# A change to a kernel

A Trainium2 kernel in raw Bass. Each change is traced through the code before it is run; then its result is given, and at the end why.

## The inputs

From the reference program:

~~~python
kernel_name = 'mk_cond_seq_d1_seqx_r4_b6d1be'
_drawn_inputs = setup_inputs
def setup_inputs(seed: int=0):
    np.random.seed(seed)
    _w = jnp.asarray
    def _rec_inputs():
        import jax
        import jax.numpy as jnp
        _rk = jax.random.key(seed)
        x = -1.528e-05 + 0.9999 * jax.random.normal(jax.random.fold_in(_rk, 1), (64, 64, 512), jnp.float32)
        _lenS = 64 - jax.random.randint(jax.random.fold_in(_rk, 7), (64,), 0, max(1, 64 // 4) + 1, jnp.int32)
        _lenS2 = 64 - jax.random.randint(jax.random.fold_in(_rk, 8), (64,), 0, max(1, 64 // 4) + 1, jnp.int32)
        itok_B_1_2 = jax.random.randint(jax.random.fold_in(_rk, 11), (64,), 1, 3, jnp.int32)
        return (x, itok_B_1_2)
    x, itok_B_1_2 = _rec_inputs()
    def _L0_cond_setup():
        import jax, jax.numpy as jnp
        import numpy as np
        B, S, H = (8, 512, 512)
        BN = 256
        E = 3
        LN_EPS = 1e-05
        key = jax.random.key(seed)
        ks = jax.random.split(key, 8)
        stream = jax.random.randint(ks[0], (B,), 0, E, dtype=jnp.int32)
        hidden_states = jax.random.normal(ks[1], (B, S, H), dtype=jnp.float32)
        W_down = jax.random.normal(ks[2], (E, H, BN), dtype=jnp.float32) * 0.02
        b_down = jnp.zeros((E, BN), dtype=jnp.float32)
        W_up = jax.random.normal(ks[3], (E, BN, H), dtype=jnp.float32) * 0.02
        b_up = jnp.zeros((E, H), dtype=jnp.float32)
        ln_w = jnp.ones((E, H), dtype=jnp.float32)
        ln_b = jnp.zeros((E, H), dtype=jnp.float32)
        return {'stream': stream, 'hidden_states': hidden_states, 'W_down': W_down, 'b_down': b_down, 'W_up': W_up, 'b_up': b_up, 'ln_w': ln_w, 'ln_b': ln_b}
    _L0_cond_all = _L0_cond_setup()
    _L0_cond_in = {k: v for k, v in _L0_cond_all.items() if k in ('W_down', 'b_down', 'W_up', 'b_up', 'ln_w', 'ln_b')}
    del _L0_cond_all
    return {'x': x, 'itok_B_1_2': itok_B_1_2, 'L0_cond_W_down': _L0_cond_in['W_down'], 'L0_cond_b_down': _L0_cond_in['b_down'], 'L0_cond_W_up': _L0_cond_in['W_up'], 'L0_cond_b_up': _L0_cond_in['b_up'], 'L0_cond_ln_w': _L0_cond_in['ln_w'], 'L0_cond_ln_b': _L0_cond_in['ln_b']}
def setup_inputs(seed=0):
    import zlib
    import numpy as np
    out = dict(_drawn_inputs(seed))
    spreads = {'L0_cond_b_down': (0.0, 0.413),
     'L0_cond_b_up': (0.0, 0.1),
     'L0_cond_ln_w': (1.0, 0.2),
     'L0_cond_ln_b': (0.0, 0.1)}
    factors = {}
    for name, (base, spread) in spreads.items():
        noise = np.random.default_rng([zlib.crc32(name.encode()), seed]).standard_normal(out[name].shape)
        drawn = base * np.exp(spread * noise) if base else spread * noise
        out[name] = jnp.asarray(drawn.astype(out[name].dtype))
    for name, factor in factors.items():
        out[name] = (out[name] * factor).astype(out[name].dtype)
    return out
~~~

## The kernel

This version passes the check below. Lines that stand in the diff are not repeated here, as marked.

~~~python
from contextlib import ExitStack
import numpy as np
import concourse.bass as bass
from concourse import mybir
P = 128
F32 = mybir.dt.float32
F32R = mybir.dt.float32r
I32 = mybir.dt.int32
ALU = mybir.AluOpType
ACT = mybir.ActivationFunctionType
SEQS, SEQ, H = 64, 64, 512
E, BN = 3, 256
EPS = 1e-5
PER_TILE = P // SEQ
TILES = SEQS // PER_TILE + (E - 1) // 2
SLOTS = TILES * PER_TILE
HC, BC = H // P, BN // P
# ... lines 18 to 27 stand in the diff
C_ALL = C_DUMP + SLOTS
T_LOAD = 0
T_STORE = SLOTS
# ... lines 31 to 43 stand in the diff
    for t in range(first, RING * loop[0]):
        step(t, t % RING, t // RING, registers(t, 1), 0)
    with eng.Fori(loop[0], loop[1]) as r:
        regs = registers(r * RING, RING)
        for k in range(RING):
            step(r * RING + k, k, r, regs, k)
    for t in range(RING * loop[1], last + 1):
# ... lines 51 to 57 stand in the diff
        def ps(name):
# ... lines 59 to 74 stand in the diff
        xs = [sb(f"x{k}", [P, H]) for k in range(RING)]
        xT_hi = [sb(f"xT_hi{k}", [P, H], F32R) for k in range(2)]
        xT_lo = [sb(f"xT_lo{k}", [P, H], F32R) for k in range(2)]
        xb = [sb(f"xb{k}", [P, H]) for k in range(RING)]
        g = [sb(f"g{k}", [P, BN]) for k in range(2)]
        gT_hi = [sb(f"gT_hi{k}", [P, BN], F32R) for k in range(2)]
# ... lines 81 to 102 stand in the diff
        gT_ps = [ps(f"gT_ps{k}") for k in range(2)]
        y_ps = [ps(f"y_ps{k}") for k in range(2)]
# ... lines 105 to 110 stand in the diff
        bu_in = sem("bu_in")
        ln_in = sem("ln_in")
        x_in = [sem(f"x_in{k}") for k in range(RING)]
# ... lines 114 to 128 stand in the diff
        xT_lo_ready = sem("xT_lo_ready")
        h_ready = sem("h_ready")
        g_ready = sem("g_ready")
        gT_ready = sem("gT_ready")
        gT_hi_ready = sem("gT_hi_ready")
        gT_lo_ready = sem("gT_lo_ready")
# ... lines 135 to 147 stand in the diff
            _, regs = nc.values_load_multi_w_load_instructions(
                table[0:1, bass.ds(column, n)], engines=[eng.engine], min_val=0, max_val=high,
                skip_runtime_bounds_check_because="the table's entries come from clamped experts and their ranks")
# ... lines 151 to 158 stand in the diff
                          res[k][s * SEQ:(s + 1) * SEQ, :]).then_inc(stored[k], 16)
# ... lines 160 to 172 stand in the diff
                                 x[bass.ds(seqs[s], 1)].rearrange("a s h -> (a s) h")).then_inc(x_in[k], 16)
            first = entries(sp, T_LOAD, RING * PER_TILE, SEQS - 1)
            load(0, first[0 * PER_TILE:])
            for e in range(E):
# ... lines 177 to 187 stand in the diff
                    loads = entries(sp, (t + RING) * PER_TILE + T_LOAD, n * PER_TILE, SEQS - 1)
                if held(t, LAG, TILES - 1 + LAG):
                    stores = entries(sp, t - LAG + T_STORE, n, OUT_SEQS - 1)
                return loads, stores
            def step(t, k, r, regs, i):
                loads, stores = regs
                if held(t, 0, TILES - 1 - RING):
                    sp.wait_ge(xT_ready, t + 1)
# ... lines 196 to 202 stand in the diff
                sp.wait_ge(stored[k], 16 * PER_TILE * len(range(k, TILES, RING)))
        @block.tensor
# ... lines 205 to 226 stand in the diff
            def wu_of(w, c, off):
# ... lines 228 to 237 stand in the diff
                    last = pe.matmul(acc, lo[:, c * P:(c + 1) * P], wd_of(c, 0, off), start=False,
                                     stop=(c == HC - 1))
                last.then_inc(h_ready, 1)
# ... lines 241 to 247 stand in the diff
                pe.wait_ge(gT_hi_ready, t + 1)
                if held(t, 2):
                    pe.wait_ge(sum_ready, t - 1)
                for c in range(BC):
                    pe.matmul(acc, hi[:, c * P:(c + 1) * P], wu_of(wu_hi, c, off), start=(c == 0), stop=False)
                    pe.matmul(acc, hi[:, c * P:(c + 1) * P], wu_of(wu_lo, c, off), start=False, stop=False)
                pe.wait_ge(gT_lo_ready, t + 1)
                for c in range(BC):
                    last = pe.matmul(acc, lo[:, c * P:(c + 1) * P], wu_of(wu_hi, c, off), start=False,
# ... lines 257 to 266 stand in the diff
            def step(t, k, r, regs, i):
                if held(t, 0, TILES - 2):
                    transpose_x(t + 1, (k + 1) % RING, r + (k + 1) // RING)
# ... lines 270 to 276 stand in the diff
                if held(t, 0, TILES - 2):
                    down(t + 1, (k + 1) % RING, regs[i + 2])
            steps(pe, registers, step, 0, TILES, (1, TILES // RING))
        @block.scalar
# ... lines 281 to 311 stand in the diff
                    act.wait_ge(stored[k], r * (16 * PER_TILE))
                act.activation(res[k][:], ys[k][:], ACT.Identity, bias=shift[k][:],
                               scale=rstd[k][:]).then_inc(norm_ready, 1)
            split_x(0, 0)
            for e in range(E):
                act.wait_ge(wu_in[e], 16)
                high(wu_hi[:, :, e], wu_raw[:, e]).then_inc(wu_hi_ready, 1)
            def registers(t, n):
                if held(t, LAG, TILES - 1 + LAG):
                    return entries(act, t - LAG + T_STORE + TILES, n, OUT_SEQS - 1)
            def step(t, k, r, regs, i):
                if held(t, 0, TILES - 1):
# ... lines 324 to 337 stand in the diff
        def _(dve):
            done = [0]
            def then(ins):
# ... lines 341 to 400 stand in the diff
            def residual(t, k):
                dve.wait_ge(y_ready, t + 1)
# ... lines 403 to 426 stand in the diff
                if held(t, 1, TILES):
                    residual(t - 1, (k - 1) % RING)
# ... lines 429 to 454 stand in the diff
                if held(t, RING):
                    pool.wait_ge(norm_ready, t - RING + 1)
                pool.tensor_tensor(rstd[k][:], var_eps[k][:], minus_half[:], ALU.pow).then_inc(rstd_ready, 1)
            def scale(t, k, off):
                pool.wait_ge(norm_ready, t + 1)
                pool.tensor_tensor(res[k][:], res[k][:], lnw_all[:, bass.ds(off, H)], ALU.mult).then_inc(scaled, 1)
            def offset(t, k, off):
# ... lines 462 to 476 stand in the diff
    import concourse.bacc as bacc
    from concourse.bass_utils import run_bass_kernel_spmd
# ... lines 479 to 484 stand in the diff
    build(nc, *args, out)
    r = run_bass_kernel_spmd(nc, [arrays], core_ids=[0])
    return r.results[0]["out"][:SEQS]
~~~

## The check

Each version is built for the chip and then run in the instruction-level simulator with its race detector on. The run must end, and the outputs must be finite and agree with the reference within bounds. A version can fail by a data race, a semaphore race, a deadlock, NaN or inf, wrong values, a read of memory that it has not written, or a refusal by the build. The simulator fills memory that was never written with NaN and refuses most reads of bytes that still belong to an earlier tile.

## Change 1, to the kernel above

~~~diff
--- before.py
+++ after.py
@@ -18,10 +18,9 @@
 RING = 4
 DUMP = SEQS
 OUT_SEQS = SEQS + E + 1
-C_IDENT = 0
-C_SLOT = C_IDENT + P
-C_EXPERT = C_SLOT + SLOTS
-C_BEFORE = C_EXPERT + E
+C_SLOT = 0
+C_STEP = C_SLOT + SLOTS
+C_BEFORE = C_STEP + E + 1
 C_ONES = C_BEFORE + SEQS
 C_SEQ = C_ONES + SEQS
 C_DUMP = C_SEQ + 1
@@ -31,13 +30,12 @@
 T_OFF = 2 * SLOTS + 1
 T_ALL = T_OFF + TILES + 2
 def constants():
-    c = np.zeros((P, C_ALL), np.float32)
-    c[:, C_IDENT:C_IDENT + P] = np.eye(P)
+    c = np.zeros((SEQS, C_ALL), np.float32)
     c[:, C_SLOT:C_SLOT + SLOTS] = np.arange(SLOTS)
-    c[:, C_EXPERT:C_EXPERT + E] = np.arange(E)
-    c[:SEQS, C_BEFORE:C_BEFORE + SEQS] = np.triu(np.ones((SEQS, SEQS)), 1)
+    c[:, C_STEP:C_STEP + E + 1] = [-1e30, *range(1, E), 1e30]
+    c[:, C_BEFORE:C_BEFORE + SEQS] = np.triu(np.ones((SEQS, SEQS)), 1)
     c[:, C_ONES:C_ONES + SEQS] = 1
-    c[:, C_SEQ] = np.arange(P)
+    c[:, C_SEQ] = np.arange(SEQS)
     c[:, C_DUMP:C_DUMP + SLOTS] = DUMP + E * (1 - np.arange(SLOTS) % 2)
     return c
 def steps(eng, registers, step, first, last, loop):
@@ -51,7 +49,7 @@
         step(t, t % RING, t // RING, registers(t, 1), 0)
 def held(t, low=0, high=10**9):
     return not isinstance(t, int) or low <= t <= high
-def build(nc, x, stream, w_down, b_down, w_up, b_up, ln_w, ln_b, const, out):
+def build(nc, x, stream, w_down, b_down, w_up, b_up, ln_w, ln_b, const, identity, out):
     with ExitStack() as ctx:
         def sb(name, shape, dt=F32):
             return ctx.enter_context(nc.sbuf_tensor(name, shape, dt))
@@ -59,16 +57,14 @@
             return ctx.enter_context(nc.psum_tensor(name, [P, 512], F32))
         def sem(name):
             return ctx.enter_context(nc.semaphore(name))
-        cst = sb("cst", [P, C_ALL])
-        ident = cst[:, C_IDENT:C_IDENT + P]
+        cst = sb("cst", [SEQS, C_ALL])
+        ident = sb("ident", [P, P])
         wd_raw = sb("wd_raw", [P, E, HC, BN])
         wu_raw = sb("wu_raw", [P, E, BC, H])
         wd = sb("wd", [P, HC, E, 2 * BN], F32R)
         wu_hi = sb("wu_hi", [P, BC, E, H], F32R)
         wu_lo = sb("wu_lo", [P, BC, E, H], F32R)
-        bd_raw = sb("bd_raw", [64, E * BN])
-        bd_parts = sb("bd_parts", [P, E * H], F32R)
-        bd_ones = sb("bd_ones", [P, P], F32R)
+        bd_all = sb("bd_all", [P, E, H])
         bu_all = sb("bu_all", [P, E * H])
         lnw_all = sb("lnw_all", [P, E * H])
         lnb_all = sb("lnb_all", [P, E * H])
@@ -81,22 +77,26 @@
         gT_lo = [sb(f"gT_lo{k}", [P, BN], F32R) for k in range(2)]
         ys = [sb(f"y{k}", [P, H]) for k in range(RING)]
         res = [sb(f"res{k}", [P, H]) for k in range(RING)]
-        bn6 = [sb(f"bn6{k}", [P, 6]) for k in range(RING)]
-        mv = [sb(f"mv{k}", [P, 2]) for k in range(RING)]
+        hb = [sb(f"hb{k}", [P, BN]) for k in range(2)]
+        row_sum = [sb(f"row_sum{k}", [P, 1]) for k in range(RING)]
+        minus_mean = [sb(f"minus_mean{k}", [P, 1]) for k in range(RING)]
+        square = sb("square", [P, H])
+        square_sum = [sb(f"square_sum{k}", [P, 1]) for k in range(RING)]
+        warm = sb("warm", [P, 1])
         var_eps = [sb(f"var_eps{k}", [P, 1]) for k in range(RING)]
         rstd = [sb(f"rstd{k}", [P, 1]) for k in range(RING)]
         shift = [sb(f"shift{k}", [P, 1]) for k in range(RING)]
         minus_half = sb("minus_half", [P, 1])
         s_idx = sb("s_idx", [SEQS, 1], I32)
-        s_e = sb("s_e", [SEQS, 4])
+        s_wrap = sb("s_wrap", [SEQS, 1], I32)
+        s_ge = sb("s_ge", [SEQS, E + 1])
         s_hot = sb("s_hot", [SEQS, E])
+        s_up_i = sb("s_up_i", [SEQS, E], I32)
         s_pad_i = sb("s_pad_i", [SEQS, E], I32)
-        s_pad = sb("s_pad", [SEQS, E])
-        s_base = sb("s_base", [SEQS, E])
-        s_pos = sb("s_pos", [SEQS, 2 + E])
+        s_prod = sb("s_prod", [SEQS, 2 * E])
+        s_pos = sb("s_pos", [SEQS, 2])
         s_place = sb("s_place", [SEQS, SLOTS])
-        s_val = sb("s_val", [SEQS, 3])
-        s_row = sb("s_row", [1, 4, SLOTS])
+        s_row = sb("s_row", [1, 3, SLOTS])
         table = sb("table", [1, T_ALL], I32)
         xT_ps = [ps(f"xT_ps{k}") for k in range(2)]
         h_ps = [ps(f"h_ps{k}") for k in range(2)]
@@ -105,6 +105,7 @@
         rank_ps, slot_ps = h_ps[0], h_ps[1]
         stream_in = sem("stream_in")
         const_in = sem("const_in")
+        ident_in = sem("ident_in")
         wd_in = [sem(f"wd_in{e}") for e in range(E)]
         wu_in = [sem(f"wu_in{e}") for e in range(E)]
         bd_in = sem("bd_in")
@@ -114,15 +115,16 @@
         stored = [sem(f"stored{k}") for k in range(RING)]
         sorting = sem("sorting")
         ranked = sem("ranked")
-        table_ready = sem("table_ready")
-        zeroed = sem("zeroed")
-        ones_ready = sem("ones_ready")
-        bd_split = sem("bd_split")
-        bd_ready = sem("bd_ready")
+        loads_ready = sem("loads_ready")
+        offsets_ready = sem("offsets_ready")
+        stores_ready = sem("stores_ready")
         wd_hi_ready = sem("wd_hi_ready")
         wd_lo_ready = sem("wd_lo_ready")
         wu_hi_ready = sem("wu_hi_ready")
         wu_lo_ready = sem("wu_lo_ready")
+        wu_lo_ready_pool = sem("wu_lo_ready_pool")
+        wd_lo_ready_pool = sem("wd_lo_ready_pool")
+        warmed = sem("warmed")
         half_ready = sem("half_ready")
         xT_ready = sem("xT_ready")
         xT_hi_ready = sem("xT_hi_ready")
@@ -135,13 +137,16 @@
         y_ready = sem("y_ready")
         xb_ready = sem("xb_ready")
         sum_ready = sem("sum_ready")
-        bn_ready = sem("bn_ready")
-        mv_ready = sem("mv_ready")
+        hb_ready = sem("hb_ready")
+        mean_ready = sem("mean_ready")
+        squares_ready = sem("squares_ready")
         eps_added = sem("eps_added")
         rstd_ready = sem("rstd_ready")
         shift_ready = sem("shift_ready")
         norm_ready = sem("norm_ready")
         scaled = sem("scaled")
+        scaled_dve = sem("scaled_dve")
+        res_ready_dve = sem("res_ready_dve")
         res_ready = sem("res_ready")
         block = ctx.enter_context(nc.Block())
         def entries(eng, column, n, high):
@@ -151,8 +156,14 @@
             return regs
         def offsets(eng, t, n):
             return entries(eng, t + T_OFF, n, (E - 1) * H)
-        def bd_row(tensor, row, step):
-            return tensor[row:row + 1, :].rearrange("p (e n) -> p e n", n=step)[:, :, 0:BN]
+        def to_all(w):
+            return w.rearrange("(a e) n -> a (e n)", a=1).to_broadcast([P, w.shape[0] * w.shape[1]])
+        def wait_result(eng, t):
+            if isinstance(t, int) and t > LAST_POOL:
+                eng.wait_ge(res_ready_dve, t - LAST_POOL)
+            else:
+                eng.wait_ge(res_ready, t + 1)
+        LAST_POOL = TILES - 3
         LAG = 5
         def store(eng, k, s, seq):
             eng.dma_start(out[bass.ds(seq, 1)].rearrange("a s h -> (a s) h"),
@@ -160,13 +171,10 @@
         @block.sync
         def _(sp):
             sp.dma_start(s_idx[:], stream.rearrange("(b a) -> b a", a=1)).then_inc(stream_in, 16)
-            sp.dma_start(cst[:], const).then_inc(const_in, 16)
             for e in range(E):
                 sp.dma_start(wd_raw[:, e],
                              w_down[e].rearrange("(c p) n -> p c n", p=P)).then_inc(wd_in[e], 16)
-            for row in (0, 32):
-                sp.dma_start(bd_raw[row:row + 1, :], b_down.rearrange("(a e) n -> a (e n)", a=1)).then_inc(bd_in, 16)
-            sp.wait_ge(table_ready, 1)
+            sp.wait_ge(loads_ready, 1)
             def load(k, seqs):
                 for s in range(PER_TILE):
                     sp.dma_start(xs[k][s * SEQ:(s + 1) * SEQ, :],
@@ -177,11 +185,12 @@
                 sp.dma_start(wu_raw[:, e],
                              w_up[e].rearrange("(c p) n -> p c n", p=P)).then_inc(wu_in[e], 16)
             load(1, first[1 * PER_TILE:])
-            sp.dma_start(bu_all[:], b_up.rearrange("(a e) n -> a (e n)", a=1).to_broadcast([P, E * H])).then_inc(bu_in, 16)
+            sp.dma_start(bu_all[:], to_all(b_up)).then_inc(bu_in, 16)
             load(2, first[2 * PER_TILE:])
-            sp.dma_start(lnw_all[:], ln_w.rearrange("(a e) n -> a (e n)", a=1).to_broadcast([P, E * H])).then_inc(ln_in, 16)
-            sp.dma_start(lnb_all[:], ln_b.rearrange("(a e) n -> a (e n)", a=1).to_broadcast([P, E * H])).then_inc(ln_in, 16)
+            sp.dma_start(lnw_all[:], to_all(ln_w)).then_inc(ln_in, 16)
+            sp.dma_start(lnb_all[:], to_all(ln_b)).then_inc(ln_in, 16)
             load(3, first[3 * PER_TILE:])
+            sp.wait_ge(stores_ready, 1)
             def registers(t, n):
                 loads = stores = None
                 if held(t, 0, TILES - 1 - RING):
@@ -196,7 +205,7 @@
                     sp.wait_ge(xb_ready, t + 1)
                     load(k, loads[i * PER_TILE:])
                 if held(t, LAG, TILES - 1 + LAG):
-                    sp.wait_ge(res_ready, t - LAG + 1)
+                    wait_result(sp, t - LAG)
                     store(sp, (k - LAG) % RING, 0, stores[i])
             steps(sp, registers, step, 0, TILES - 1 + LAG, (2, (TILES - RING) // RING))
             for k in range(RING):
@@ -205,22 +214,24 @@
         def _(pe):
             pe.wait_ge(const_in, 16)
             pe.wait_ge(sorting, SORT_HOT)
-            pe.matmul(rank_ps[0:SEQS, 0:E], cst[0:SEQS, C_BEFORE:C_BEFORE + SEQS], s_hot[:],
+            pe.matmul(rank_ps[0:SEQS, 0:E], cst[:, C_BEFORE:C_BEFORE + SEQS], s_hot[:],
                       start=True, stop=True)
-            pe.matmul(rank_ps[0:SEQS, E:2 * E], cst[0:SEQS, C_ONES:C_ONES + SEQS], s_hot[:],
+            pe.matmul(rank_ps[0:SEQS, E:2 * E], cst[:, C_ONES:C_ONES + SEQS], s_hot[:],
                       start=True, stop=True).then_inc(ranked, 1)
             pe.wait_ge(sorting, SORT_PLACE)
-            for j in range(3):
-                last = pe.matmul(slot_ps[0:1, j * SLOTS:(j + 1) * SLOTS], s_val[:, j:j + 1], s_place[:],
-                                 start=True, stop=True)
+            for row, values in enumerate(((cst[:, C_SEQ:C_SEQ + 1],), (s_ge[:, 1:2], s_ge[:, 2:3]),
+                                          (cst[:, C_ONES:C_ONES + 1],))):
+                for n, v in enumerate(values):
+                    last = pe.matmul(slot_ps[0:1, row * SLOTS:(row + 1) * SLOTS], v, s_place[:],
+                                     start=(n == 0), stop=(n == len(values) - 1))
             last.then_inc(ranked, 1)
-            pe.wait_ge(table_ready, 1)
+            pe.wait_ge(ident_in, 16)
             def transpose_x(t, k, r):
                 pe.wait_ge(x_in[k], (r + 1) * (16 * PER_TILE))
                 if held(t, 2):
                     pe.wait_ge(xT_lo_ready, t - 1)
                 for c in range(HC):
-                    last = pe.transpose(xT_ps[k % 2][:, c * P:(c + 1) * P], xs[k][:, c * P:(c + 1) * P], ident)
+                    last = pe.transpose(xT_ps[k % 2][:, c * P:(c + 1) * P], xs[k][:, c * P:(c + 1) * P], ident[:])
                 last.then_inc(xT_ready, 1)
             def wd_of(c, part, off):
                 return wd[:, c].rearrange("p e n -> p (e n)")[:, bass.ds(off + part * BN, BN)]
@@ -228,10 +239,9 @@
                 return w[:, c].rearrange("p e n -> p (e n)")[:, bass.ds(off, H)]
             def down(t, k, off):
                 hi, lo, acc = xT_hi[k % 2], xT_lo[k % 2], h_ps[k % 2][:, 0:BN]
-                pe.matmul(acc, bd_ones[:], bd_parts[:, bass.ds(off, BN)], start=True, stop=False)
                 pe.wait_ge(xT_hi_ready, t + 1)
                 for c in range(HC):
-                    pe.matmul(acc, hi[:, c * P:(c + 1) * P], wd_of(c, 0, off), start=False, stop=False)
+                    pe.matmul(acc, hi[:, c * P:(c + 1) * P], wd_of(c, 0, off), start=(c == 0), stop=False)
                     pe.matmul(acc, hi[:, c * P:(c + 1) * P], wd_of(c, 1, off), start=False, stop=False)
                 pe.wait_ge(xT_lo_ready, t + 1)
                 for c in range(HC):
@@ -241,7 +251,7 @@
             def transpose_g(t, k):
                 pe.wait_ge(g_ready, t + 1)
                 for c in range(BC):
-                    last = pe.transpose(gT_ps[k % 2][:, c * P:(c + 1) * P], g[k % 2][:, c * P:(c + 1) * P], ident)
+                    last = pe.transpose(gT_ps[k % 2][:, c * P:(c + 1) * P], g[k % 2][:, c * P:(c + 1) * P], ident[:])
                 last.then_inc(gT_ready, 1)
             def up(t, k, off):
                 hi, lo, acc = gT_hi[k % 2], gT_lo[k % 2], y_ps[k % 2][:]
@@ -257,10 +267,10 @@
                                      stop=(c == BC - 1))
                 last.then_inc(y_ready, 1)
             transpose_x(0, 0, 0)
-            pe.wait_ge(bd_ready, 1)
-            pe.wait_ge(ones_ready, 3)
             pe.wait_ge(wd_hi_ready, E)
-            pe.wait_ge(wd_lo_ready, E)
+            pe.wait_ge(wd_lo_ready, E - 1)
+            pe.wait_ge(wd_lo_ready_pool, 1)
+            pe.wait_ge(offsets_ready, 1)
             down(0, 0, offsets(pe, 0, 1)[0])
             def registers(t, n):
                 return offsets(pe, t - 1, n + 2)
@@ -270,7 +280,8 @@
                 if held(t, 1):
                     if isinstance(t, int) and t == 1:
                         pe.wait_ge(wu_hi_ready, E)
-                        pe.wait_ge(wu_lo_ready, E)
+                        pe.wait_ge(wu_lo_ready, E - 1)
+                        pe.wait_ge(wu_lo_ready_pool, 1)
                     up(t - 1, (k - 1) % RING, regs[i])
                 if held(t, 0, TILES - 1):
                     transpose_g(t, k)
@@ -281,31 +292,36 @@
         def _(act):
             def high(dst, src):
                 return act.activation(dst, src, ACT.Copy)
+            act.dma_start(cst[:], const).then_inc(const_in, 16)
+            act.dma_start(ident[:], identity).then_inc(ident_in, 16)
+            act.wait_ge(half_ready, 1)
+            act.activation(warm[:], minus_half[:], ACT.Gelu)
             for e in range(E):
                 act.wait_ge(wd_in[e], 16)
                 high(wd[:, :, e, 0:BN], wd_raw[:, e]).then_inc(wd_hi_ready, 1)
-            act.wait_ge(bd_in, 32)
-            act.wait_ge(zeroed, 1)
-            for row in (0, 32):
-                high(bd_row(bd_parts, row, H), bd_row(bd_raw, row, BN)).then_inc(bd_split, 1)
+            act.dma_start(bd_all[:, :, 0:BN], to_all(b_down).rearrange("p (e n) -> p e n", e=E)).then_inc(bd_in, 16)
             def split_x(t, k):
                 act.wait_ge(xT_ready, t + 1)
                 if held(t, 2):
                     act.wait_ge(h_ready, t - 1)
                 high(xT_hi[k % 2][:], xT_ps[k % 2][:]).then_inc(xT_hi_ready, 1)
             def gelu(t, k):
-                act.wait_ge(h_ready, t + 1)
-                act.activation(g[k % 2][:], h_ps[k % 2][:, 0:BN], ACT.Gelu).then_inc(g_ready, 1)
+                act.wait_ge(hb_ready, t + 1)
+                act.activation(g[k % 2][:], hb[k % 2][:], ACT.Gelu).then_inc(g_ready, 1)
             def split_g(t, k):
                 act.wait_ge(gT_ready, t + 1)
                 if held(t, 2):
                     act.wait_ge(y_ready, t - 1)
                 high(gT_hi[k % 2][:], gT_ps[k % 2][:, 0:BN]).then_inc(gT_hi_ready, 1)
-            def add_eps(t, k):
-                act.wait_ge(mv_ready, t + 1)
+            def variance(t, k):
+                act.wait_ge(mean_ready, t + 1)
                 if held(t, RING):
                     act.wait_ge(rstd_ready, t - RING + 1)
-                act.activation(var_eps[k][:], mv[k][:, 1:2], ACT.Copy, bias=EPS).then_inc(eps_added, 1)
+                act.activation(square[:], ys[k][:], ACT.Square, bias=minus_mean[k][:],
+                               accum_out=square_sum[k][:]).then_inc(squares_ready, 1)
+                act.wait_ge(squares_ready, t + 1)
+                act.activation(var_eps[k][:], square_sum[k][:], ACT.Copy, bias=EPS,
+                               scale=1.0 / H).then_inc(eps_added, 1)
             def normalise(t, k, r):
                 act.wait_ge(shift_ready, t + 1)
                 if held(t, RING):
@@ -324,14 +340,14 @@
                     gelu(t, k)
                 if held(t, 0, TILES - 2):
                     split_x(t + 1, (k + 1) % RING)
-                if held(t, 2, TILES + 1):
-                    add_eps(t - 2, (k - 2) % RING)
                 if held(t, 0, TILES - 1):
                     split_g(t, k)
-                if held(t, 3, TILES + 2):
+                if held(t, 1, TILES):
+                    variance(t - 1, (k - 1) % RING)
+                if held(t, 3, LAST_POOL + 3):
                     normalise(t - 3, (k - 3) % RING, r + (k - 3) // RING)
                 if held(t, LAG, TILES - 1 + LAG):
-                    act.wait_ge(res_ready, t - LAG + 1)
+                    wait_result(act, t - LAG)
                     store(act, (k - LAG) % RING, 1, regs[i])
             steps(act, registers, step, 0, TILES - 1 + LAG, (2, TILES // RING))
         @block.vector
@@ -341,60 +357,65 @@
                 done[0] += 1
                 ins.then_inc(sorting, 1)
                 dve.wait_ge(sorting, done[0])
-            dve.memset(bd_parts[:].bitcast(F32), 0.0).then_inc(zeroed, 1)
             dve.memset(minus_half[:], -0.5).then_inc(half_ready, 1)
-            then(dve.memset(s_base[:], 0.0))
             then(dve.memset(table[:], 0))
             dve.wait_ge(stream_in, 16)
+            then(dve.tensor_scalar(s_wrap[:], s_idx[:], 0.0, float(E), ALU.is_lt, ALU.mult))
+            then(dve.tensor_tensor(s_wrap[:], s_idx[:], s_wrap[:], ALU.add))
             dve.wait_ge(const_in, 16)
-            then(dve.tensor_copy(s_e[:, 0:1], s_idx[:]))
-            then(dve.tensor_scalar(s_e[:, 1:2], s_e[:, 0:1], 0.0, float(E), ALU.is_lt, ALU.mult))
-            then(dve.tensor_tensor(s_e[:, 2:3], s_e[:, 0:1], s_e[:, 1:2], ALU.add))
-            then(dve.tensor_scalar(s_e[:, 3:4], s_e[:, 2:3], 0.0, float(E - 1), ALU.max, ALU.min))
-            then(dve.tensor_scalar(s_hot[:], cst[0:SEQS, C_EXPERT:C_EXPERT + E], s_e[:, 3:4], None, ALU.is_equal))
+            then(dve.tensor_scalar(s_ge[:], cst[:, C_STEP:C_STEP + E + 1], s_wrap[:], None, ALU.is_le))
+            then(dve.tensor_tensor(s_hot[:], s_ge[:, 0:E], s_ge[:, 1:E + 1], ALU.subtract))
             assert done[0] == SORT_HOT
-            then(dve.tensor_copy(s_val[:, 0:1], cst[0:SEQS, C_SEQ:C_SEQ + 1]))
-            then(dve.tensor_copy(s_val[:, 1:2], s_e[:, 3:4]))
-            then(dve.tensor_copy(s_val[:, 2:3], cst[0:SEQS, C_ONES:C_ONES + 1]))
             dve.wait_ge(ranked, 1)
-            then(dve.tensor_scalar(s_pad_i[:], rank_ps[0:SEQS, E:2 * E], float(PER_TILE - 1), None, ALU.add))
-            then(dve.tensor_scalar(s_pad_i[:], s_pad_i[:], 1, 1, ALU.logical_shift_right, ALU.logical_shift_left))
-            then(dve.tensor_copy(s_pad[:], s_pad_i[:]))
-            then(dve.tensor_copy(s_base[:, 1:2], s_pad[:, 0:1]))
-            then(dve.tensor_tensor(s_base[:, 2:3], s_pad[:, 0:1], s_pad[:, 1:2], ALU.add))
-            then(dve.tensor_tensor(s_base[:], s_base[:], rank_ps[0:SEQS, 0:E], ALU.add))
-            then(dve.scalar_tensor_tensor(out=s_pos[:, 2:2 + E], in0=s_base[:], scalar=1.0, in1=s_hot[:],
+            then(dve.tensor_scalar(s_up_i[:], rank_ps[0:SEQS, E:2 * E], float(PER_TILE - 1), None, ALU.add))
+            then(dve.tensor_scalar(s_pad_i[:], s_up_i[:], 1, 1, ALU.logical_shift_right, ALU.logical_shift_left))
+            then(dve.scalar_tensor_tensor(out=s_prod[:, 0:E], in0=s_hot[:], scalar=1.0, in1=rank_ps[0:SEQS, 0:E],
                                           op0=ALU.mult, op1=ALU.mult, accum_out=s_pos[:, 0:1]))
-            then(dve.tensor_scalar(s_place[:], cst[0:SEQS, C_SLOT:C_SLOT + SLOTS], s_pos[:, 0:1], None, ALU.is_equal))
+            then(dve.scalar_tensor_tensor(out=s_prod[:, E:2 * E - 1], in0=s_pad_i[:, 0:E - 1], scalar=1.0,
+                                          in1=s_ge[:, 1:E], op0=ALU.mult, op1=ALU.mult,
+                                          accum_out=s_pos[:, 1:2]))
+            then(dve.tensor_scalar(s_place[:], cst[:, C_SLOT:C_SLOT + SLOTS], s_pos[:, 0:1], s_pos[:, 1:2],
+                                   ALU.subtract, ALU.is_equal))
             assert done[0] == SORT_PLACE
             dve.wait_ge(ranked, 2)
             seq, expert, taken = (slot_ps[0:1, j * SLOTS:(j + 1) * SLOTS] for j in range(3))
             first = expert.rearrange("a (t s) -> a t s", s=PER_TILE)[:, :, 0]
-            then(dve.tensor_copy(table[0:1, T_LOAD:T_LOAD + SLOTS], seq))
-            then(dve.tensor_scalar(table[0:1, T_OFF:T_OFF + TILES], first, float(H), None, ALU.mult))
-            then(dve.tensor_scalar(s_row[:, 0, :], taken, -1.0, 1.0, ALU.mult, ALU.add))
+            dve.tensor_copy(table[0:1, T_LOAD:T_LOAD + SLOTS], seq).then_inc(loads_ready, 1)
+            dve.tensor_scalar(table[0:1, T_OFF:T_OFF + TILES], first, float(H), None,
+                              ALU.mult).then_inc(offsets_ready, 1)
             row1 = s_row[:, 1, :].rearrange("a (t s) -> a t s", s=PER_TILE)
             dump = cst[0:1, C_DUMP:C_DUMP + SLOTS].rearrange("a (t s) -> a t s", s=PER_TILE)
             for s in range(PER_TILE):
-                then(dve.tensor_tensor(row1[:, :, s], dump[:, :, s], first, ALU.add))
+                dve.tensor_tensor(row1[:, :, s], dump[:, :, s], first, ALU.add)
+            then(dve.tensor_scalar(s_row[:, 0, :], taken, -1.0, 1.0, ALU.mult, ALU.add))
             then(dve.tensor_tensor(s_row[:, 2, :], s_row[:, 1, :], s_row[:, 0, :], ALU.mult))
             dve.tensor_tensor(table[0:1, T_STORE:T_STORE + SLOTS].rearrange("a (s t) -> a t s", s=PER_TILE),
                               s_row[:, 2, :].rearrange("a (t s) -> a t s", s=PER_TILE),
-                              seq.rearrange("a (t s) -> a t s", s=PER_TILE), ALU.add).then_inc(table_ready, 1)
+                              seq.rearrange("a (t s) -> a t s", s=PER_TILE), ALU.add).then_inc(stores_ready, 1)
             def low(dst, whole, high):
                 return dve.tensor_tensor(dst, whole, high, ALU.subtract)
-            for e in range(E):
+            for e in range(1, E):
                 dve.wait_ge(wd_hi_ready, e + 1)
                 low(wd[:, :, e, BN:2 * BN], wd_raw[:, e], wd[:, :, e, 0:BN].bitcast(F32)).then_inc(wd_lo_ready, 1)
-            dve.wait_ge(bd_split, 2)
-            part = bd_row(bd_parts, 32, H)
-            low(part, bd_row(bd_raw, 32, BN), part.bitcast(F32)).then_inc(bd_ready, 1)
             def split_x(t, k):
                 dve.wait_ge(xT_hi_ready, t + 1)
                 low(xT_lo[k % 2][:], xT_ps[k % 2][:], xT_hi[k % 2][:].bitcast(F32)).then_inc(xT_lo_ready, 1)
             def split_g(t, k):
                 dve.wait_ge(gT_hi_ready, t + 1)
                 low(gT_lo[k % 2][:], gT_ps[k % 2][:, 0:BN], gT_hi[k % 2][:].bitcast(F32)).then_inc(gT_lo_ready, 1)
+            def finish(t, k):
+                off = offsets(dve, t, 1)[0]
+                dve.wait_ge(ln_in, 32)
+                dve.wait_ge(mean_ready, t + 1)
+                dve.wait_ge(stored[k], 16 * PER_TILE * (t // RING))
+                dve.scalar_tensor_tensor(out=res[k][:], in0=ys[k][:], scalar=minus_mean[k][:],
+                                         in1=lnw_all[:, bass.ds(off, H)], op0=ALU.add,
+                                         op1=ALU.mult).then_inc(scaled_dve, 1)
+                dve.wait_ge(scaled_dve, t - LAST_POOL)
+                dve.wait_ge(rstd_ready, t + 1)
+                dve.scalar_tensor_tensor(out=res[k][:], in0=res[k][:], scalar=rstd[k][:],
+                                         in1=lnb_all[:, bass.ds(off, H)], op0=ALU.mult,
+                                         op1=ALU.add).then_inc(res_ready_dve, 1)
             def add_bias(t, k, r, off):
                 dve.wait_ge(x_in[k], (r + 1) * (16 * PER_TILE))
                 dve.tensor_tensor(xb[k][:], xs[k][:], bu_all[:, bass.ds(off, H)], ALU.add).then_inc(xb_ready, 1)
@@ -403,24 +424,29 @@
                 dve.wait_ge(xb_ready, t + 1)
                 if held(t, RING):
                     dve.wait_ge(norm_ready, t - RING + 1)
-                dve.tensor_tensor(ys[k][:], y_ps[k % 2][:], xb[k][:], ALU.add).then_inc(sum_ready, 1)
-            def statistics(t, k):
+                dve.scalar_tensor_tensor(out=ys[k][:], in0=y_ps[k % 2][:], scalar=1.0, in1=xb[k][:],
+                                         op0=ALU.mult, op1=ALU.add, accum_out=row_sum[k][:]).then_inc(sum_ready, 1)
+            def mean(t, k):
                 dve.wait_ge(sum_ready, t + 1)
-                dve.bn_stats(bn6[k][:], ys[k][:]).then_inc(bn_ready, 1)
-            def aggregate(t, k):
-                dve.bn_aggr(mv[k][:], bn6[k][:]).then_inc(mv_ready, 1)
+                dve.tensor_scalar(minus_mean[k][:], row_sum[k][:], -1.0 / H, None, ALU.mult).then_inc(mean_ready, 1)
             def shifts(t, k):
                 dve.wait_ge(rstd_ready, t + 1)
-                dve.scalar_tensor_tensor(out=shift[k][:], in0=mv[k][:, 0:1], scalar=-1.0, in1=rstd[k][:],
-                                         op0=ALU.mult, op1=ALU.mult).then_inc(shift_ready, 1)
+                dve.tensor_scalar(shift[k][:], minus_mean[k][:], rstd[k][:], None, ALU.mult).then_inc(shift_ready, 1)
+            def down_bias(t, k, off):
+                dve.wait_ge(h_ready, t + 1)
+                dve.tensor_tensor(hb[k % 2][:], h_ps[k % 2][:, 0:BN], bd_rows[:, bass.ds(off, BN)],
+                                  ALU.add).then_inc(hb_ready, 1)
+            bd_rows = bd_all[:].rearrange("p e n -> p (e n)")
             split_x(0, 0)
-            for e in range(E):
+            for e in range(1, E):
                 dve.wait_ge(wu_hi_ready, e + 1)
                 low(wu_lo[:, :, e], wu_raw[:, e], wu_hi[:, :, e].bitcast(F32)).then_inc(wu_lo_ready, 1)
+            dve.wait_ge(bd_in, 16)
+            down_bias(0, 0, offsets(dve, 0, 1)[0])
             dve.wait_ge(bu_in, 16)
             add_bias(0, 0, 0, offsets(dve, 0, 1)[0])
             def registers(t, n):
-                return offsets(dve, t + 1, n) if held(t, 0, TILES - 2) else None
+                return offsets(dve, t, n + 1) if held(t, 0, TILES - 1) else None
             def step(t, k, r, regs, i):
                 if held(t, 0, TILES - 2):
                     split_x(t + 1, (k + 1) % RING)
@@ -429,26 +455,26 @@
                 if held(t, 0, TILES - 1):
                     split_g(t, k)
                 if held(t, 1, TILES):
-                    statistics(t - 1, (k - 1) % RING)
+                    mean(t - 1, (k - 1) % RING)
                 if held(t, 0, TILES - 2):
-                    add_bias(t + 1, (k + 1) % RING, r + (k + 1) // RING, regs[i])
-                if held(t, 1, TILES):
-                    dve.wait_ge(bn_ready, t)
-                    if held(t, 1 + RING):
-                        dve.wait_ge(eps_added, t - RING)
-                if held(t, 2, TILES + 1):
+                    add_bias(t + 1, (k + 1) % RING, r + (k + 1) // RING, regs[i + 1])
+                if held(t, 2, LAST_POOL + 2):
                     shifts(t - 2, (k - 2) % RING)
-                if held(t, 1, TILES):
-                    aggregate(t - 1, (k - 1) % RING)
+                if held(t, 0, TILES - 2):
+                    down_bias(t + 1, (k + 1) % RING, regs[i + 1])
+                if isinstance(t, int) and t - 1 > LAST_POOL:
+                    finish(t - 1, (k - 1) % RING)
             steps(dve, registers, step, 0, TILES + 1, (2, TILES // RING))
         @block.gpsimd
         def _(pool):
-            pool.memset(bd_ones[:].bitcast(F32), 0.0).then_inc(ones_ready, 1)
-            pool.wait_ge(ones_ready, 1)
-            for row in (0, 32):
-                pool.memset(bd_ones[row:row + 1, :].bitcast(F32), 1.0).then_inc(ones_ready, 1)
+            def low(dst, whole, high):
+                return pool.tensor_tensor(dst, whole, high, ALU.subtract)
+            pool.wait_ge(wd_hi_ready, 1)
+            low(wd[:, :, 0, BN:2 * BN], wd_raw[:, 0], wd[:, :, 0, 0:BN].bitcast(F32)).then_inc(wd_lo_ready_pool, 1)
+            pool.wait_ge(wu_hi_ready, 1)
+            low(wu_lo[:, :, 0], wu_raw[:, 0], wu_hi[:, :, 0].bitcast(F32)).then_inc(wu_lo_ready_pool, 1)
             pool.wait_ge(half_ready, 1)
-            pool.wait_ge(table_ready, 1)
+            pool.wait_ge(offsets_ready, 1)
             pool.wait_ge(ln_in, 32)
             def inverse_std(t, k):
                 pool.wait_ge(eps_added, t + 1)
@@ -462,15 +488,15 @@
                 pool.wait_ge(scaled, t + 1)
                 pool.tensor_tensor(res[k][:], res[k][:], lnb_all[:, bass.ds(off, H)], ALU.add).then_inc(res_ready, 1)
             def registers(t, n):
-                return offsets(pool, t - 1, n) if held(t, 1, TILES) else None
+                return offsets(pool, t - 1, n) if held(t, 1, LAST_POOL + 1) else None
             def step(t, k, r, regs, i):
                 if held(t, 0, TILES - 1):
                     inverse_std(t, k)
-                if held(t, 1, TILES):
+                if held(t, 1, LAST_POOL + 1):
                     scale(t - 1, (k - 1) % RING, regs[i])
                     offset(t - 1, (k - 1) % RING, regs[i])
             steps(pool, registers, step, 0, TILES, (1, TILES // RING))
-SORT_HOT, SORT_PLACE = 7, 18
+SORT_HOT, SORT_PLACE = 5, 10
 _INS = ["x", "itok_B_1_2", "L0_cond_W_down", "L0_cond_b_down", "L0_cond_W_up", "L0_cond_b_up",
         "L0_cond_ln_w", "L0_cond_ln_b"]
 def kernel(**inputs):
@@ -479,6 +505,7 @@
     nc = bacc.Bacc("TRN2", target_bir_lowering=False, num_devices=1)
     arrays = {name: np.ascontiguousarray(inputs[name]) for name in _INS}
     arrays["constants"] = constants()
+    arrays["identity"] = np.eye(P, dtype=np.float32)
     args = [nc.dram_tensor(name, a.shape, mybir.dt.from_np(a.dtype), kind="ExternalInput").ap()
             for name, a in arrays.items()]
     out = nc.dram_tensor("out", (OUT_SEQS, SEQ, H), F32, kind="ExternalOutput").ap()
~~~

### Trace

1. The diff in order.
   - Constants: `C_IDENT` and `C_EXPERT` go, `C_STEP` comes, and `cst` becomes `[64, C_ALL]`. The identity becomes a separate input and the tile `ident`.
   - Tiles: `bd_all` replaces the split bias. `hb`, `row_sum`, `minus_mean`, `square`, `square_sum` and `warm` are new. The sort scratch is renamed.
   - Semaphores: `table_ready` splits into `loads_ready`, `offsets_ready` and `stores_ready`. Pool, `hb`, mean, squares and `_dve` semaphores are added.
   - SP: waits `loads_ready`, later `stores_ready`; stores go through `wait_result`.
   - PE: new slot matmuls, no bias matmul, split weight waits.
   - ACT: loads constants and bias, warms Gelu, computes the variance from squares.
   - DVE: new sort, row sums, `down_bias`, `finish` for the last tiles.
   - Pool: low parts for expert 0; scale and offset only up to `LAST_POOL`.
   - `SORT_HOT, SORT_PLACE = 5, 10`.

2. Do the sort counts match? The `then` calls are: `table` memset 1, `s_wrap` 2 and 3, `s_ge` 4, `s_hot` 5. Next come `s_up_i` 6, `s_pad_i` 7, the two products 8 and 9, and `s_place` 10. Both asserts hold.

3. Are the sort values right? For expert 1, `s_ge` over steps [-1e30, 1, 2, 1e30] is [1,1,0,0], and the neighbour difference gives `s_hot` = [0,1,0]. The base is pad0·ge1 + pad1·ge2 = pad0. `s_place` tests slot − rank == base. The expert row is ge1 + ge2 through two matmuls, the first with start and the second without, so it adds where the first set the bits. The pointer scalar `s_wrap` is int32; the Trainium skill's VectorE page lets a [P,1] scalar be read at its own dtype and converted. This closes.

4. Who orders table reads? SP waits `loads_ready` for T_LOAD and `stores_ready` before T_STORE. PE and Pool wait `offsets_ready`. DVE reads offsets itself after two later `then` calls have waited, and the page on PSUM says the VectorE queue is strict FIFO. ACT reads T_STORE first at t = 5, after `hb_ready` waits, and `hb_ready` comes from DVE work issued after the table. This closes too.

5. Can PE overwrite `slot_ps` (`h_ps[1]`) while DVE still reads it? `down(1)` comes after `transpose_g(0)`, which waits `g_ready` 1, from `gelu(0)`, from `hb_ready` 1, from `down_bias(0)`, behind all table work on DVE. `rank_ps` is released by `SORT_PLACE`. No overlap.

6. Does the new bias path reuse buffers safely? `down(t+1)` writes `h_ps[(t+1)%2]`, last read by `down_bias(t-1)`; `transpose_g(t)` waits `g_ready` t+1, which implies `hb_ready` t+1. `hb[(t+1)%2]` was read by `gelu(t-1)`; DVE passed `split_g(t)`, whose `gT_hi_ready` t+1 comes from ACT after that gelu. `bd_all` columns 0:BN of each expert are filled before `bd_in` 16, and an offset e·512 reads exactly those.

7. Weights: DVE does experts 1 and 2 and increments `wd_lo_ready` twice; Pool does expert 0. PE waits `E - 1` and 1. The same holds for `wu_lo`. Each count is reachable.

8. Statistics: `residual(t)` waits `norm_ready` t−3, which follows `variance(t-4)` and `normalise(t-4)` on ACT, so `row_sum`, `minus_mean`, `ys` and `shift` are free. `var_eps` is guarded by `rstd_ready` t−3. ACT waits `squares_ready` before reading `square_sum`. In the middle, at t = 10, DVE `shifts(8)` needs `rstd_ready` 9, from Pool `inverse_std(8)`, which waits `eps_added` 9 from ACT `variance(8)` in ACT step 9, which needs `mean_ready` 9 from DVE step 9. There is no cycle.

9. Now the last trips. SEQS = 64 and PER_TILE = 2 give TILES = 32 + 1 = 33, with tiles 0 to 32, and `LAST_POOL = TILES - 3` = 30. DVE runs `steps(dve, registers, step, 0, TILES + 1, (2, TILES // RING))`: t = 0 to 7 unrolled, the loop for 8 to 31, then `for t in range(RING * loop[1], last + 1)`, which is t = 32, 33, 34. PE confirms the inclusive end, since its last = TILES = 33 is needed for `up(32)`.

10. Which trips call `finish`? The guard is `if isinstance(t, int) and t - 1 > LAST_POOL`, with no upper bound. At t = 32 it runs `finish(31)`, at t = 33 `finish(32)`. At t = 34, 33 > 30 holds, so `finish(33, 1)` is issued for a tile that does not exist.

11. Does that extra call get through? `offsets(dve, 33, 1)` reads T_OFF + 33, below T_ALL = T_OFF + 35, a zero from the memset. `ln_in` 32 is met. `stored[1]` is asked for 32·8 = 256; tiles 1, 5, ..., 29 are eight, so 256 arrives. Then `dve.wait_ge(mean_ready, t + 1)` asks for 34. `mean` is called under `held(t, 1, TILES)`, t = 1 to 33, one increment each: `mean_ready` ends at 33, and no other line raises it. DVE waits for ever. The wait on `rstd_ready` 34 behind it would fail likewise, since Pool makes 33.

12. Does anything fail sooner? Tiles 31 and 32: `wait_result` asks `res_ready_dve` 1 and 2, both given at t = 32 and 33. `normalise` stops at 30, and `norm_ready` reaches 31, enough for the largest wait of 30. Pool stops scaling at 30. SP and ACT can store everything and finish; only DVE is left standing.

13. Forecast: the sorting, bias and statistics changes trace clean. The fault certain on every schedule is the unbounded `finish` guard meeting trip t = 34, where DVE waits for `mean_ready` 34 against a total of 33. The outputs would already be stored, but the run cannot end. A refusal of a new operand by the build is the lesser possibility.

Verdict before the run: it deadlocks (chance of passing: 4 in 100).

### Result

The version deadlocked.

~~~text
DeadlockException: Deadlock detected!
simulate(): machine quiescent with 5 timeline(s) still parked — deadlock:
  The program has branches, so an instruction said to be still to come may never run.
  Core 0: DVE is stuck at I-2284 (EventSemaphore, just before kernel.py:411): mean_ready (Sem145) is 33 and must be >= 34. Everything found on this core that adds to it has run; DVE I-2262 (TensorScalarPtr, kernel.py:431) is the last in program order.
  Core 0: PE is stuck at I-2452 (EventSemaphore, just after kernel.py:266): barrier_Pool_Activation_PE_DVE_SP_release (Sem97) is 0 and must be >= 1. PL I-2459 (EventSemaphore) would add 4, but comes 1 instruction after I-2458, where PL is stuck.
  Core 0: SP is stuck at I-2456 (EventSemaphore): barrier_Pool_Activation_PE_DVE_SP_release (Sem97) is 0 and must be >= 1. PL I-2459 (EventSemaphore) would add 4, but comes 1 instruction after I-2458, where PL is stuck.
  Core 0: ACT is stuck at I-2450 (EventSemaphore, just after kernel.py:169): barrier_Pool_Activation_PE_DVE_SP_release (Sem97) is 0 and must be >= 1. PL I-2459 (EventSemaphore) would add 4, but comes 1 instruction after I-2458, where PL is stuck.
  Core 0: PL is stuck at I-2458 (EventSemaphore, just after kernel.py:483): barrier_Pool_Activation_PE_DVE_SP_gather (Sem96) is 3 and must be >= 4. DVE I-2453 (Drain, just after kernel.py:416) would add 1, but comes 7 instructions after I-2284, where DVE is stuck.
~~~

## Trying a fix

Steps 10 and 11 found this fault: the message's DVE wait at I-2284, `mean_ready` 33 against 34, is the one inside `finish(33, 1)`. The other four engines only wait at the closing barrier for DVE. The guard needs an upper bound at `TILES`.

~~~diff
--- before.py
+++ after.py
@@ -463,5 +463,5 @@
                 if held(t, 0, TILES - 2):
                     down_bias(t + 1, (k + 1) % RING, regs[i + 1])
-                if isinstance(t, int) and t - 1 > LAST_POOL:
+                if isinstance(t, int) and LAST_POOL < t - 1 < TILES:
                     finish(t - 1, (k - 1) % RING)
             steps(dve, registers, step, 0, TILES + 1, (2, TILES // RING))
~~~

With the bound, `finish` runs for tiles 31 and 32 only, and trip 34 issues no work, so DVE reaches the barrier that the other engines already hold. No semaphore count changes: `res_ready_dve` still reaches 2, the number that `wait_result` asks for. The failed run had passed every other wait. What remains open is the comparison of values, which a deadlocked run never reaches, though the sort, bias and variance arithmetic traces clean. Chance of passing: 93 in 100.

The patched version passed the check.

The run confirms that the guard's bound cures the fault: the patched version ends with right values; it was not run on a chip. It gives up nothing, as trip 34 held no other call. The cause's "needs an upper bound" is too strong: ending DVE's `steps` at `TILES` instead of `TILES + 1` would serve. The forecast's "had passed every other wait" is false: the barrier waits and the later waits of `finish(33, 1)` had not passed.

## Why change 1 failed

The deciding rule is the code's own semaphore count: a wait for more than all the increments the program can give never ends. Before the change, every DVE call on the last trips stood under `held` with an upper limit. Trip 34 existed for `shifts(32)`; the change now ends `shifts` at `LAST_POOL + 2`, that is at trip 32.

A chip would hang too, because no instruction can raise `mean_ready` far enough. That was not run; the Trainium skill's page on debugging hangs lists unsatisfiable semaphore waits as a cause.

The trace in hindsight. Steps 9 to 11 decided it, and their numbers recount. Step 11 has two waits in the wrong order: `finish` waits on `mean_ready` before `stored[k]`, so DVE never reaches the wait for 256. The verdict does not depend on that order.

Step 12 has two false statements. "enough for the largest wait of 30" is wrong: Pool's `scale(30)` waits `norm_ready` 31, which is still met, since `normalise` runs for tiles 0 to 30. "only DVE is left standing" is also wrong: the message shows five timelines parked, the other four at the closing barrier.

Step 1's "The sort scratch is renamed" is not right either: `s_e`, `s_pad`, `s_base` and `s_val` go, and `s_wrap`, `s_ge`, `s_up_i` and `s_prod` are new tiles. The verdict does not rest on it.

Step 11's "no other line raises it" agrees with the message, which says everything found that adds to `mean_ready` has run. The patched version settles step 13's doubt about a refused operand, since the same operands build there.

To carry over. When a change adds a call to the last trips of a software pipeline, run the inclusive end of that engine's loop by hand and compare the tile index with the last tile and with the final count of each semaphore the call waits on.
